# A change to a kernel

A Trainium2 kernel in raw Bass. Each change is traced through the code before it is run; then its result is given, and at the end why.

## The inputs

From the reference program:

~~~python
kernel_name = 'mk_adj_ffn_d1_adj_r2_e9e28b'
~~~

The reference program's inputs, by name, type and shape:

~~~text
x: float32 [4096, 128]
adj: int32 [4096, 4096]
L0_gnn_weight: float32 [256, 128]
L0_gnn_bias: float32 [128]
L0_ffn_Wr: float32 [128, 8]
L0_ffn_br: float32 [8]
L0_ffn_W1: float32 [8, 128, 256]
L0_ffn_b1: float32 [8, 256]
L0_ffn_W2: float32 [8, 256, 128]
L0_ffn_b2: float32 [8, 128]
L0_ffn_gamma: float32 [128]
L0_ffn_beta: float32 [128]
~~~

## The kernel

This version passes the check below.

~~~python
import math
from contextlib import ExitStack
import concourse.bass as bass
from concourse import mybir
from concourse.alu_op_type import AluOpType as ALU
F32 = mybir.dt.float32
F32R = mybir.dt.float32r
F16 = mybir.dt.float16
I32 = mybir.dt.int32
U32 = mybir.dt.uint32
ACT = mybir.ActivationFunctionType
AX = mybir.AxisListType
def gnn_moe_kernel(nc, x, adj, gnn_weight, gnn_bias, Wr, br, W1, b1, W2, b2, gamma, beta, out):
    P = 128
    Q, L = 4, 32
    N, D = x.shape
    E, _, F = W1.shape
    T = N // P
    QS = N // Q
    EPS = 1e-5
    CAPACITY = float(math.ceil(N * 1.25 / E))
    TOPK = 2
    NC = F // P
    HC = TOPK * NC
    TC = 4
    NF = T // TC
    FW = TC * P
    LAST = T - 1
    SLOTS = 8
    DW = 2 * D + 1
    FILL, WARM = 6, 22
    with ExitStack() as ctx:
        def sb(name, shape, dt=F32):
            return ctx.enter_context(nc.sbuf_tensor(name, shape, dt))
        def sem(name):
            return ctx.enter_context(nc.semaphore(name))
        adj_16 = [sb(f"adj_16_{s}", [P, Q, QS], F16) for s in range(SLOTS)]
        adj_t = [sb(f"adj_t{s}", [P, T // 2, P, 2], F16) for s in range(4)]
        y_parts = sb("y_parts", [P, T, DW], F16)
        x_res = sb("x_res", [P, T, D])
        xs = sb("xs", [P, T, D])
        xn_hi = sb("xn_hi", [P, T * P], F32R)
        xn_lo = sb("xn_lo", [P, T * P], F32R)
        w1_hi = sb("w1_hi", [P, TOPK * F], F32R)
        w1_lo = sb("w1_lo", [P, TOPK * F], F32R)
        b1_rows = sb("b1_rows", [E * NC, P])
        b1_all = sb("b1_all", [P, E * NC])
        wg = sb("wg", [P, 2, D])
        bg_all = sb("bg_all", [P, D])
        wr = sb("wr", [P, E])
        br_all = sb("br_all", [P, E])
        gamma_all = sb("gamma_all", [P, D])
        beta_all = sb("beta_all", [P, D])
        ident = sb("ident", [P, P])
        avg = sb("avg", [P, P])
        neg_half = sb("neg_half", [P, 8])
        eps_const = sb("eps_const", [P, 2])
        ones_col = sb("ones_col", [P, 1])
        col_sum = sb("col_sum", [P, NF])
        bn6 = sb("bn6", [P, T, 6])
        mv1 = sb("mv1", [P, T, 2])
        rstd1 = sb("rstd1", [P, T])
        bn6b = sb("bn6b", [P, 2, 6])
        mv2 = sb("mv2", [P, T, 2])
        var2 = sb("var2", [P, 1])
        rstd2 = sb("rstd2", [P, T])
        rdeg = sb("rdeg", [P, 2])
        scale_16 = sb("scale_16", [P, 1], F16)
        scale_32 = sb("scale_32", [P, 2])
        (LOGITS, NEG_MAX_1, EXP_1, SUM_1, INV_SUM, WEIGHTS_1, WR_MEAN, INV_LOAD, SCALED, NEG_MAX_2, EXP_2, SUM_2,
         WEIGHTS_2, TOP, NEG_MAX_3, EXP_3, SUM_3, SCALE, TOP_WEIGHTS, REST_SUM, WR_SUMS, WR_REST, UNREAD) = range(23)
        route = sb("route", [P, 23, E])
        top_idx = sb("top_idx", [P, 8], U32)
        b1_sel = sb("b1_sel", [P, TOPK, NC])
        b2_sel = sb("b2_sel", [P, D])
        was_16 = [adj_16[s][:, :, :].rearrange("p m s -> p (m s)").bitcast(F32) for s in range(SLOTS)]
        was_turned = [adj_t[s][:, :, :, :].rearrange("p b r e -> p (b r e)").bitcast(F32) for s in range(2)]
        w2_sel = was_16[5][:, 0:HC * D].rearrange("p (k d) -> p k d", k=HC)
        hid = [[was_turned[s][:, k * FW:(k + 1) * FW] for k in range(HC)] for s in range(2)]
        w1_all = was_16[0]
        w2_all = was_16[1].rearrange("p (k d) -> p k d", k=E * NC)
        b2_all = was_16[2][:, 0:E * D]
        x_turned = [xs[:, s * TC:(s + 1) * TC, :].rearrange("p t d -> p (t d)") for s in range(2)]
        w_squared = xs[:, 2 * TC, :]
        def slots(home, n, tiles):
            return [was_16[home][:, n * FW + s * tiles * D:n * FW + (s + 1) * tiles * D]
                    .rearrange("p (t d) -> p t d", t=tiles) for s in range(2)]
        skip, ysum, centred = slots(3, 0, TC), slots(3, 2, 2), slots(3, 3, 2)
        result = [slots(4, s, 2) for s in range(2)]
        bn6c = [sb(f"bn6c{h}", [P, 2, 6]) for h in range(2)]
        mv3 = [sb(f"mv3_{h}", [P, 2, 2]) for h in range(2)]
        var3 = [sb(f"var3_{h}", [P, 2]) for h in range(2)]
        rstd3 = [sb(f"rstd3_{h}", [P, 2]) for h in range(2)]
        bank = [ctx.enter_context(nc.psum_tensor(f"bank{i}", [P, 512], F32)) for i in range(8)]
        p_agg = [bank[s][:, 0:DW] for s in range(4)]
        p_wmean, p_wsq = bank[0][:, 0:2 * D], bank[1][:, 0:D]
        p_turn = [bank[4], bank[5]]
        p_col, p_logit, p_b1 = bank[7][:, 0:1], bank[7][:, 8:8 + E], bank[7][:, P:P + E * NC]
        p_y = [[bank[4 + 2 * s + h][:, 0:2 * P] for h in range(2)] for s in range(2)]
        def p_lin(t, part):
            g, j = t // TC, t % TC
            home = (bank[6], bank[7], bank[2], bank[3])[2 * (g % 2) + j // 2]
            c = (j % 2) * 2 * D + part * D
            return home[:, c:c + D]
        x_in = [sem(f"x_in{h}") for h in range(2)]
        wg_in = sem("wg_in")
        weights_in = sem("weights_in")
        consts_set = sem("consts_set")
        late_in = sem("late_in")
        adj_in = [[sem(f"adj_in{s}_{k}") for k in range(Q)] for s in range(SLOTS)]
        pool_step = sem("pool_step")
        wmean_done = sem("wmean_done")
        wc_done = sem("wc_done")
        wsq_done = sem("wsq_done")
        wsq_summed = sem("wsq_summed")
        wsq_max = sem("wsq_max")
        inv_rms = sem("inv_rms")
        scale_done = sem("scale_done")
        w_scaled = sem("w_scaled")
        scale_spread = sem("scale_spread")
        bn1_done = sem("bn1_done")
        stats1_done = sem("stats1_done")
        rstd1_done = sem("rstd1_done")
        xt_done = sem("xt_done")
        xt_copied = sem("xt_copied")
        lin_done = sem("lin_done")
        y_hi_done = sem("y_hi_done")
        y_lo_done = sem("y_lo_done")
        self_added = sem("self_added")
        bias_added = sem("bias_added")
        turned = sem("turned")
        agg_done = sem("agg_done")
        rdeg_done = sem("rdeg_done")
        hi_added = sem("hi_added")
        x2_done = sem("x2_done")
        bn2_done = sem("bn2_done")
        stats2_done = sem("stats2_done")
        var2_done = sem("var2_done")
        rstd2_done = sem("rstd2_done")
        norm2_done = sem("norm2_done")
        beta_added = sem("beta_added")
        xnt_done = sem("xnt_done")
        xnt_copied = sem("xnt_copied")
        xn_lo_done = sem("xn_lo_done")
        w1_ready = sem("w1_ready")
        b1_ready = sem("b1_ready")
        chain = sem("chain")
        col_summed = sem("col_summed")
        wr_scaled = sem("wr_scaled")
        b1_turned = sem("b1_turned")
        b1_kept = sem("b1_kept")
        logits_done = sem("logits_done")
        exp_asked = sem("exp_asked")
        exp_done = sem("exp_done")
        sel_done = sem("sel_done")
        hid_mm_done = sem("hid_mm_done")
        gelu_done = sem("gelu_done")
        y_mm_done = sem("y_mm_done")
        skip_done = sem("skip_done")
        ysum_done = sem("ysum_done")
        bn3_done = sem("bn3_done")
        stats3_done = sem("stats3_done")
        var3_done = sem("var3_done")
        rstd3_done = sem("rstd3_done")
        centred_done = sem("centred_done")
        result_done = sem("result_done")
        stored = [[sem(f"stored{s}_{h}") for h in range(2)] for s in range(2)]
        x_q = x.rearrange("(q h b a e) f -> h q a b (e f)", q=Q, h=2, a=L, e=2)
        out_t = out.rearrange("(q b a e) f -> b e q a f", q=Q, a=L, e=2)
        adj_v = adj.rearrange("(m b c e) (q s) -> b e q c m s", m=Q, c=L, e=2, q=Q)
        block = ctx.enter_context(nc.Block())
        def load_x(queue, h, q):
            queue.dma_start(x_res[L * q:L * q + L, h * T // 2:(h + 1) * T // 2, :], x_q[h, q]).then_inc(x_in[h], 16)
        @block.sync
        def _(sp):
            for h in range(2):
                for q in range(2):
                    load_x(sp, h, q)
            for dst, src in (
                    (bg_all[:, :], gnn_bias.partition_broadcast(P)),
                    (wr[:, :], Wr),
                    (br_all[:, :], br.partition_broadcast(P)),
                    (gamma_all[:, :], gamma.partition_broadcast(P)),
                    (beta_all[:, :], beta.partition_broadcast(P)),
                    (b1_rows[:, :], b1.rearrange("e (c f) -> (e c) f", c=NC))):
                sp.dma_start(dst, src).then_inc(weights_in, 16)
            sp.wait_ge(turned, 4 * (T - SLOTS + 2))
            sp.dma_start(w1_all.rearrange("d (e f) -> d e f", e=E), W1.rearrange("e d f -> d e f"))\
              .then_inc(late_in, 16)
            sp.dma_start(w2_all, W2.rearrange("e (c f) d -> f (e c) d", c=NC)).then_inc(late_in, 16)
            sp.wait_ge(turned, 4 * (T - SLOTS + 3))
            sp.dma_start(b2_all, b2.rearrange("e d -> (e d)").partition_broadcast(P)).then_inc(late_in, 16)
            for p in range(2 * NF):
                s, h = p // 2 % 2, p % 2
                for t in range(2):
                    sp.wait_ge(result_done, 2 * p + t + 1)
                    sp.dma_start(out_t[p, t], result[s][h][:, t, :]).then_inc(stored[s][h], 16)
            for s in range(2):
                for h in range(2):
                    sp.wait_ge(stored[s][h], 16 * NF)
        @block.scalar
        def _(act):
            act.dma_start(wg[:, :, :], gnn_weight.rearrange("(h f) o -> f h o", h=2)).then_inc(wg_in, 16)
            for h in range(2):
                for q in range(2, Q):
                    load_x(act, h, q)
            def copy_xt(g):
                act.wait_ge(xt_done, g + 1)
                if g >= 2:
                    act.wait_ge(lin_done, TC * (g - 1))
                act.activation(x_turned[g % 2], p_turn[g % 2][:, :], ACT.Copy).then_inc(xt_copied, 1)
            def high_y(g):
                act.wait_ge(rstd1_done, g + 1)
                for t in range(TC * g, TC * g + TC):
                    act.wait_ge(lin_done, t // 2 * 2 + 2)
                    act.activation(y_parts[:, t, 0:D], p_lin(t, 0), ACT.Copy, scale=rstd1[:, t:t + 1])\
                       .then_inc(y_hi_done, 1)
            def keep_high(g):
                act.wait_ge(xnt_done, TC * g + TC)
                act.activation(xn_hi[:, g * FW:(g + 1) * FW], p_turn[g % 2][:, :], ACT.Copy,
                               accum_out=col_sum[:, g:g + 1]).then_inc(xnt_copied, 1)
            copy_xt(0)
            for g in range(1, NF + 1):
                if g < NF:
                    copy_xt(g)
                high_y(g - 1)
            for g in range(NF - 1):
                keep_high(g)
            act.wait_ge(xnt_done, T)
            act.activation(xn_hi[:, (NF - 1) * FW:NF * FW], p_turn[(NF - 1) % 2][:, :], ACT.Copy).then_inc(xnt_copied, 1)
            act.wait_ge(exp_asked, 1)
            act.activation(route[:, EXP_1, :], route[:, LOGITS, :], ACT.Exp, bias=route[:, NEG_MAX_1, 0:1],
                           accum_out=route[:, SUM_1, 0:1]).then_inc(exp_done, 1)
            act.wait_ge(exp_asked, 2)
            act.activation(route[:, EXP_2, :], route[:, SCALED, :], ACT.Exp, bias=route[:, NEG_MAX_2, 0:1],
                           accum_out=route[:, SUM_2, 0:1]).then_inc(exp_done, 1)
            act.wait_ge(exp_asked, 3)
            act.activation(route[:, EXP_3, 0:TOPK], route[:, TOP, 0:TOPK], ACT.Exp, bias=route[:, NEG_MAX_3, 0:1],
                           accum_out=route[:, SUM_3, 0:1]).then_inc(exp_done, 1)
            act.activation(route[:, UNREAD, 0:1], neg_half[:, 0:1], ACT.Gelu)
            for f in range(NF):
                for k in range(HC):
                    if f == 0 and k % NC == 0:
                        act.wait_ge(b1_ready, k // NC + 1)
                    act.wait_ge(hid_mm_done, HC * f + k + 1)
                    if k == 0 and f >= 2:
                        act.wait_ge(y_mm_done, TC * f - TC)
                    act.activation(hid[f % 2][k], bank[k][:, :], ACT.Gelu,
                                   bias=b1_sel[:, k // NC, k % NC:k % NC + 1]).then_inc(gelu_done, 1)
        @block.gpsimd
        def _(pool):
            pool.memset(avg[:, :], 1.0 / P).then_inc(consts_set, 1)
            pool.memset(ident[:, :], 0.0).then_inc(pool_step, 1)
            pool.wait_ge(pool_step, 1)
            pool.affine_select(out=ident[:, :], in_=ident[:, :], compare_op=ALU.not_equal, fill=1.0, base=0,
                               pattern=[[-1, P]], channel_multiplier=1).then_inc(consts_set, 1)
            pool.memset(neg_half[:, :], -0.5).then_inc(consts_set, 1)
            pool.memset(eps_const[:, :], EPS).then_inc(consts_set, 1)
            pool.memset(ones_col[:, :], 1.0).then_inc(consts_set, 1)
            def load(i):
                s = i % SLOTS
                if i >= SLOTS:
                    pool.wait_ge(turned, 4 * (i - SLOTS) + 4)
                for q in (0, 2, 1, 3):
                    pool.dma_start(adj_16[s][L * q:L * q + L, :, :], adj_v[i // 2, i % 2, q]).then_inc(adj_in[s][q], 16)
            for i in range(4):
                load(i)
            pool.wait_ge(consts_set, 5)
            pool.wait_ge(wsq_max, 1)
            pool.tensor_tensor(scale_32[:, 1:2], scale_32[:, 0:1], neg_half[:, 0:1], ALU.pow).then_inc(inv_rms, 1)
            def first_deviations(g):
                r = rstd1[:, TC * g:TC * g + TC]
                pool.wait_ge(stats1_done, TC * g + TC)
                pool.tensor_scalar(r, mv1[:, TC * g:TC * g + TC, 1], EPS, None, ALU.add).then_inc(pool_step, 1)
                pool.wait_ge(pool_step, 2 + g)
                pool.tensor_tensor(r, r, neg_half[:, 0:TC], ALU.pow).then_inc(rstd1_done, 1)
            for g in range(2):
                first_deviations(g)
            pool.wait_ge(scale_done, 1)
            pool.tensor_copy(y_parts[:, :, 2 * D:DW], scale_16[:, :].unsqueeze(1).broadcast_to([P, T, 1]))\
                .then_inc(scale_spread, 1)
            for g in range(2, NF):
                first_deviations(g)
                if g % 2 == 0 or g == NF - 1:
                    load(3 + (g + 1) // 2)
            pool.wait_ge(weights_in, 16 * 6)
            for g in range(NF):
                pool.wait_ge(self_added, TC * g + TC)
                pool.tensor_tensor(x_res[:, TC * g:TC * g + TC, :], x_res[:, TC * g:TC * g + TC, :],
                                   bg_all[:, :].unsqueeze(1).broadcast_to([P, TC, D]), ALU.add).then_inc(bias_added, 1)
                if g == 2 or g == 4:
                    load(SLOTS + g // 2 - 1)
            def inverse_deviation(i):
                pool.wait_ge(stats2_done, i + 1)
                if i >= 1:
                    pool.wait_ge(rstd2_done, i)
                pool.tensor_tensor(var2[:, :], mv2[:, i, 1:2], eps_const[:, 0:1], ALU.add).then_inc(var2_done, 1)
                pool.wait_ge(var2_done, i + 1)
                pool.tensor_tensor(rstd2[:, i:i + 1], var2[:, :], neg_half[:, 0:1], ALU.pow).then_inc(rstd2_done, 1)
            def add_beta(i):
                pool.wait_ge(norm2_done, i + 1)
                pool.tensor_tensor(x_res[:, i, :], x_res[:, i, :], beta_all[:, :], ALU.add).then_inc(beta_added, 1)
            for i in range(T):
                inverse_deviation(i)
                if i + 2 + SLOTS < T:
                    load(i + 2 + SLOTS)
                if i >= 1:
                    add_beta(i - 1)
            add_beta(LAST)
            def skips(f):
                pool.tensor_tensor(skip[f % 2], xs[:, TC * f:TC * f + TC, :],
                                   b2_sel[:, :].unsqueeze(1).broadcast_to([P, TC, D]), ALU.add)\
                    .then_inc(skip_done, 1)
            def rstds(p, h):
                pool.wait_ge(stats3_done, 2 * p + 2)
                pool.tensor_tensor(var3[h][:, :], mv3[h][:, :, 1], eps_const[:, :], ALU.add).then_inc(var3_done, 1)
                pool.wait_ge(var3_done, p + 1)
                pool.tensor_tensor(rstd3[h][:, :], var3[h][:, :], neg_half[:, 0:2], ALU.pow)\
                    .then_inc(rstd3_done, 1)
            pool.wait_ge(sel_done, 1)
            skips(0)
            skips(1)
            for f in range(NF):
                for h in range(2):
                    rstds(2 * f + h, h)
                if f + 2 < NF:
                    pool.wait_ge(ysum_done, 2 * f + 2)
                    skips(f + 2)
        @block.vector
        def _(dve):
            def stats1(g):
                for t in range(TC * g, TC * g + TC):
                    dve.bn_stats(bn6[:, t, :], x_res[:, t, :]).then_inc(bn1_done, 1)
                for t in range(TC * g, TC * g + TC):
                    dve.wait_ge(bn1_done, t + 1)
                    dve.bn_aggr(mv1[:, t, :], bn6[:, t, :]).then_inc(stats1_done, 1)
            dve.wait_ge(wmean_done, 1)
            dve.tensor_tensor(wg[:, :, :].rearrange("p h o -> p (h o)"), wg[:, :, :].rearrange("p h o -> p (h o)"),
                              p_wmean, ALU.subtract).then_inc(wc_done, 1)
            dve.wait_ge(wc_done, 1)
            dve.tensor_tensor(w_squared, wg[:, 0, :], wg[:, 0, :], ALU.mult).then_inc(wsq_done, 1)
            dve.wait_ge(x_in[0], 16 * Q)
            stats1(0)
            dve.wait_ge(wsq_summed, 1)
            dve.reduce_max(scale_32[:, 0:1], p_wsq, AX.X).then_inc(chain, 1)
            dve.wait_ge(chain, 1)
            dve.tensor_scalar(scale_32[:, 0:1], scale_32[:, 0:1], 1e-30, None, ALU.add).then_inc(wsq_max, 1)
            stats1(1)
            dve.wait_ge(inv_rms, 1)
            dve.tensor_scalar(scale_32[:, 1:2], scale_32[:, 1:2], 312.5, 60000.0, ALU.mult, ALU.min).then_inc(chain, 1)
            dve.wait_ge(chain, 2)
            dve.tensor_scalar(scale_16[:, :], scale_32[:, 1:2], 6.2e-5, None, ALU.max).then_inc(scale_done, 1)
            dve.wait_ge(scale_done, 1)
            dve.tensor_copy(scale_32[:, 0:1], scale_16[:, :]).then_inc(chain, 1)
            dve.wait_ge(chain, 3)
            dve.tensor_scalar(wg[:, 0, :], wg[:, 0, :], scale_32[:, 0:1], None, ALU.mult).then_inc(w_scaled, 1)
            for g in range(2, NF):
                if g == NF // 2:
                    dve.wait_ge(x_in[1], 16 * Q)
                stats1(g)
            def turn(i, m):
                if m == 0:
                    for q in range(Q):
                        dve.wait_ge(adj_in[i % SLOTS][q], 16 * (i // SLOTS + 1))
                if i >= 4:
                    dve.wait_ge(agg_done, i - 3)
                dve.transpose(
                    adj_t[i % 4][:, :, m * L:m * L + L, :].rearrange("p b r e -> p b (r e)").bitcast(U32),
                    adj_16[i % SLOTS][:, m, :].bitcast(U32)).then_inc(turned, 1)
            def own_and_low_y(g):
                dve.wait_ge(rstd1_done, g + 1)
                for t in range(TC * g, TC * g + TC):
                    dve.wait_ge(y_hi_done, t // 2 * 2 + 2)
                    dve.scalar_tensor_tensor(y_parts[:, t, D:2 * D], p_lin(t, 0), rstd1[:, t:t + 1],
                                             y_parts[:, t, 0:D], ALU.mult, ALU.subtract).then_inc(y_lo_done, 1)
                    dve.scalar_tensor_tensor(x_res[:, t, :], p_lin(t, 1), rstd1[:, t:t + 1], x_res[:, t, :],
                                             ALU.mult, ALU.add).then_inc(self_added, 1)
            for g in range(NF):
                own_and_low_y(g)
                for m in range(2):
                    turn(g // 2, 2 * (g % 2) + m)
            def add_high(i):
                dve.wait_ge(agg_done, i + 1)
                dve.reciprocal(rdeg[:, i % 2:i % 2 + 1], p_agg[i % 4][:, 2 * D:DW]).then_inc(rdeg_done, 1)
                dve.wait_ge(bias_added, i // TC + 1)
                dve.wait_ge(rdeg_done, i + 1)
                dve.scalar_tensor_tensor(x_res[:, i, :], p_agg[i % 4][:, 0:D], rdeg[:, i % 2:i % 2 + 1],
                                         x_res[:, i, :], ALU.mult, ALU.add).then_inc(hi_added, 1)
            def add_low(i):
                dve.wait_ge(hi_added, i + 1)
                dve.scalar_tensor_tensor(x_res[:, i, :], p_agg[i % 4][:, D:2 * D], rdeg[:, i % 2:i % 2 + 1],
                                         x_res[:, i, :], ALU.mult, ALU.add).then_inc(x2_done, 1)
            def stats2(i):
                dve.wait_ge(x2_done, i + 1)
                if i >= 2:
                    dve.wait_ge(stats2_done, i - 1)
                dve.bn_stats(bn6b[:, i % 2, :], x_res[:, i, :]).then_inc(bn2_done, 1)
            def aggregate_stats(i):
                dve.wait_ge(bn2_done, i + 1)
                dve.bn_aggr(mv2[:, i, :], bn6b[:, i % 2, :]).then_inc(stats2_done, 1)
            def normalise(i):
                dve.wait_ge(rstd2_done, i + 1)
                dve.wait_ge(stats2_done, i + 1)
                dve.tensor_scalar(xs[:, i, :], x_res[:, i, :], mv2[:, i, 0:1], rstd2[:, i:i + 1],
                                  ALU.subtract, ALU.mult).then_inc(norm2_done, 1)
            def low_part(g):
                dve.wait_ge(xnt_copied, g + 1)
                dve.tensor_tensor(xn_lo[:, g * FW:(g + 1) * FW], p_turn[g % 2][:, :],
                                  xn_hi[:, g * FW:(g + 1) * FW].bitcast(F32), ALU.subtract).then_inc(xn_lo_done, 1)
            for i in range(2, T + 2):
                if TC <= i < T:
                    turn(i, 0)
                    turn(i, 1)
                add_high(i - 2)
                if TC <= i < T:
                    turn(i, 2)
                    turn(i, 3)
                add_low(i - 2)
                stats2(i - 2)
                if i >= 3:
                    normalise(i - 3)
                aggregate_stats(i - 2)
                if i == 7:
                    dve.wait_ge(b1_turned, 1)
                    dve.tensor_copy(b1_all[:, :], p_b1).then_inc(b1_kept, 1)
                if i >= 10 and i % TC == 2 and i < T:
                    low_part(i // TC - 2)
                if i == 20:
                    dve.wait_ge(weights_in, 16 * 6)
                    dve.tensor_scalar(route[:, WR_MEAN, :], wr[:, :], float(P) / N, None, ALU.mult).then_inc(chain, 1)
            normalise(LAST)
            links = [4]
            def link(ins):
                links[0] += 1
                ins.then_inc(chain, 1)
                dve.wait_ge(chain, links[0])
            def row(i, n=E):
                return route[:, i, 0:n]
            dve.wait_ge(chain, 4)
            dve.wait_ge(xnt_copied, NF - 1)
            link(dve.reduce_sum(row(REST_SUM, 1), col_sum[:, 0:NF - 1], AX.X))
            link(dve.tensor_scalar(row(WR_REST), row(WR_MEAN), row(REST_SUM, 1), None, ALU.mult))
            dve.wait_ge(col_summed, 1)
            dve.scalar_tensor_tensor(row(WR_SUMS), row(WR_MEAN), p_col, row(WR_REST), ALU.mult, ALU.add).then_inc(wr_scaled, 1)
            low_part(NF - 2)
            dve.wait_ge(logits_done, 1)
            link(dve.tensor_tensor(row(LOGITS), p_logit, br_all[:, :], ALU.add))
            dve.reduce_max(row(NEG_MAX_1, 1), row(LOGITS), AX.X, negate=True).then_inc(exp_asked, 1)
            low_part(NF - 1)
            dve.wait_ge(exp_done, 1)
            link(dve.reciprocal(row(INV_SUM, 1), row(SUM_1, 1)))
            link(dve.tensor_scalar(row(WEIGHTS_1), row(EXP_1), row(INV_SUM, 1), None, ALU.mult))
            link(dve.reciprocal(row(INV_LOAD), row(WEIGHTS_1)))
            link(dve.tensor_scalar(row(SCALE), row(INV_LOAD), CAPACITY / N, 1.0, ALU.mult, ALU.min))
            link(dve.tensor_tensor(row(SCALED), row(WEIGHTS_1), row(SCALE), ALU.mult))
            dve.reduce_max(row(NEG_MAX_2, 1), row(SCALED), AX.X, negate=True).then_inc(exp_asked, 1)
            dve.wait_ge(exp_done, 2)
            link(dve.reciprocal(row(INV_SUM, 1), row(SUM_2, 1)))
            link(dve.tensor_scalar(row(WEIGHTS_2), row(EXP_2), row(INV_SUM, 1), None, ALU.mult))
            link(dve.max(row(TOP), row(WEIGHTS_2)))
            link(dve.max_index(top_idx[:, :], row(TOP), row(WEIGHTS_2)))
            dve.tensor_scalar(row(NEG_MAX_3, 1), row(TOP, 1), -1.0, None, ALU.mult).then_inc(exp_asked, 1)
            dve.wait_ge(late_in, 48)
            dve.wait_ge(b1_kept, 1)
            chosen = []
            for k in range(TOPK):
                chosen.append(dve.value_load(top_idx[0:1, k:k + 1], min_val=0, max_val=E - 1))
                dve.tensor_copy(w1_hi[:, k * F:k * F + F], w1_all[:, bass.ds(chosen[k] * F, F)]).then_inc(w1_ready, 1)
                dve.tensor_copy(b1_sel[:, k, :], b1_all[:, bass.ds(chosen[k] * NC, NC)]).then_inc(b1_ready, 1)
                dve.wait_ge(w1_ready, 2 * k + 1)
                dve.tensor_tensor(w1_lo[:, k * F:k * F + F], w1_all[:, bass.ds(chosen[k] * F, F)],
                                  w1_hi[:, k * F:k * F + F].bitcast(F32), ALU.subtract).then_inc(w1_ready, 1)
            dve.wait_ge(exp_done, 3)
            link(dve.reciprocal(row(INV_SUM, 1), row(SUM_3, 1)))
            link(dve.tensor_scalar(row(TOP_WEIGHTS, TOPK), row(EXP_3, TOPK), row(INV_SUM, 1), None, ALU.mult))
            for k in range(TOPK):
                dve.tensor_scalar(w2_sel[:, NC * k:NC * k + NC, :], w2_all[:, bass.ds(chosen[k] * NC, NC), :],
                                  route[:, TOP_WEIGHTS, k:k + 1], None, ALU.mult)
            link(dve.tensor_scalar(b2_sel[:, :], b2_all[:, bass.ds(chosen[0] * D, D)], route[:, TOP_WEIGHTS, 0:1], None,
                                   ALU.mult))
            dve.scalar_tensor_tensor(b2_sel[:, :], b2_all[:, bass.ds(chosen[1] * D, D)], route[:, TOP_WEIGHTS, 1:2],
                                     b2_sel[:, :], ALU.mult, ALU.add).then_inc(sel_done, 1)
            def add_up(f, h):
                dve.wait_ge(y_mm_done, f * TC + 2 * h + 2)
                dve.wait_ge(skip_done, f + 1)
                dve.tensor_tensor(ysum[h], p_y[f % 2][h].rearrange("p (t d) -> p t d", t=2),
                                  skip[f % 2][:, 2 * h:2 * h + 2, :], ALU.add).then_inc(ysum_done, 1)
            def statistics(f, h):
                dve.wait_ge(ysum_done, f * 2 + h + 1)
                for t in range(2):
                    dve.bn_stats(bn6c[h][:, t, :], ysum[h][:, t, :]).then_inc(bn3_done, 1)
            def centre(f, h):
                for t in range(2):
                    dve.bn_aggr(mv3[h][:, t, :], bn6c[h][:, t, :]).then_inc(stats3_done, 1)
                dve.wait_ge(stats3_done, f * 4 + 2 * h + 2)
                for t in range(2):
                    dve.scalar_tensor_tensor(centred[h][:, t, :], ysum[h][:, t, :], mv3[h][:, t, 0:1],
                                             gamma_all[:, :], ALU.subtract, ALU.mult).then_inc(centred_done, 1)
            def emit(f, h, t):
                dve.wait_ge(rstd3_done, f * 2 + h + 1)
                dve.wait_ge(centred_done, f * 4 + 2 * h + 2)
                if f >= 2:
                    dve.wait_ge(stored[f % 2][h], f // 2 * 32)
                dve.scalar_tensor_tensor(result[f % 2][h][:, t, :], centred[h][:, t, :], rstd3[h][:, t:t + 1],
                                         x_res[:, f * TC + 2 * h + t, :], ALU.mult, ALU.add).then_inc(result_done, 1)
            dve.wait_ge(beta_added, T)
            for f in range(NF):
                for h in range(2):
                    before = (f, 0) if h == 1 else (f - 1, 1)
                    add_up(f, h)
                    statistics(f, h)
                    if f >= 1 or h == 1:
                        emit(*before, 0)
                    dve.wait_ge(bn3_done, f * 4 + 2 * h + 2)
                    if f >= 1 or h == 1:
                        emit(*before, 1)
                    centre(f, h)
            emit(NF - 1, 1, 0)
            emit(NF - 1, 1, 1)
        @block.tensor
        def _(pe):
            pe.wait_ge(wg_in, 16)
            pe.wait_ge(consts_set, 5)
            pe.matmul(p_wmean, avg[:, :], wg[:, :, :].rearrange("p h o -> p (h o)"), start=True, stop=True)\
              .then_inc(wmean_done, 1)
            def turn_x(g):
                if g % (NF // 2) == 0:
                    pe.wait_ge(x_in[g // (NF // 2)], 16 * Q)
                if g >= 2:
                    pe.wait_ge(xt_copied, g - 1)
                for j in range(TC):
                    mm = pe.transpose(p_turn[g % 2][:, j * P:j * P + P], x_res[:, TC * g + j, :], ident[:, :])
                mm.then_inc(xt_done, 1)
            def linear(g):
                pe.wait_ge(xt_copied, g + 1)
                if g >= 2:
                    pe.wait_ge(self_added, TC * (g - 1))
                for j in range(TC):
                    t = TC * g + j
                    home = (bank[6], bank[7], bank[2], bank[3])[2 * (g % 2) + j // 2]
                    pe.matmul(home[:, (j % 2) * 2 * D:(j % 2 + 1) * 2 * D], x_turned[g % 2][:, j * P:j * P + P],
                              wg[:, :, :].rearrange("p h o -> p (h o)"), start=True, stop=True).then_inc(lin_done, 1)
            turn_x(0)
            pe.wait_ge(wsq_done, 1)
            pe.matmul(p_wsq, avg[:, :], w_squared, start=True, stop=True).then_inc(wsq_summed, 1)
            turn_x(1)
            pe.wait_ge(w_scaled, 1)
            for g in range(NF):
                linear(g)
                if g + 2 < NF:
                    turn_x(g + 2)
            def aggregate(i):
                pe.wait_ge(turned, 4 * i + 4)
                if i >= 4:
                    pe.wait_ge(x2_done, i - 3)
                for t in range(T):
                    mm = pe.matmul(p_agg[i % 4], adj_t[i % 4][:, t // 2, :, t % 2], y_parts[:, t, :],
                                   start=(t == 0), stop=(t == T - 1))
                mm.then_inc(agg_done, 1)
            def turn_xn(i):
                pe.wait_ge(norm2_done, i + 1)
                g, j = i // TC, i % TC
                if g >= 2 and j == 0:
                    pe.wait_ge(xn_lo_done, g - 1)
                pe.transpose(p_turn[g % 2][:, j * P:j * P + P], xs[:, i, :], ident[:, :]).then_inc(xnt_done, 1)
            def sum_up_last():
                for j in range(TC):
                    pe.wait_ge(norm2_done, T - TC + j + 1)
                    mm = pe.matmul(p_col, xs[:, T - TC + j, :], ones_col[:, :], start=(j == 0), stop=(j == TC - 1))
                mm.then_inc(col_summed, 1)
            def keep_busy(products):
                for i in range(products):
                    pe.matmul(bank[0][:, 0:2 * P], y_parts[:, i, 0:P], y_parts[:, i, 0:2 * P], start=True, stop=True)
            pe.wait_ge(y_lo_done, T)
            pe.wait_ge(self_added, T)
            pe.wait_ge(scale_spread, 1)
            for i in range(T):
                aggregate(i)
                if i == 1:
                    pe.wait_ge(weights_in, 16 * 6)
                    pe.transpose(p_b1, b1_rows[:, :], ident[0:E * NC, 0:E * NC]).then_inc(b1_turned, 1)
                if i >= 4:
                    turn_xn(i - 4)
            for i in range(T - 4, T - 1):
                turn_xn(i)
            keep_busy(FILL)
            sum_up_last()
            turn_xn(LAST)
            pe.wait_ge(wr_scaled, 1)
            pe.matmul(p_logit, avg[:, :], route[:, WR_SUMS, :], start=True, stop=True).then_inc(logits_done, 1)
            keep_busy(WARM)
            def hidden(f, j):
                pe.wait_ge(xn_lo_done, f + 1)
                for k in range(j * NC, j * NC + NC):
                    if f == 0 and k % NC == 0:
                        pe.wait_ge(w1_ready, 2 * j + 2)
                    if f >= 1:
                        pe.wait_ge(gelu_done, HC * f - HC + k + 1)
                    ks, cols = slice(k * P, k * P + P), slice(f * FW, (f + 1) * FW)
                    pe.matmul(bank[k][:, :], w1_hi[:, ks], xn_hi[:, cols], start=True, stop=False)
                    pe.matmul(bank[k][:, :], w1_hi[:, ks], xn_lo[:, cols], start=False, stop=False)
                    pe.matmul(bank[k][:, :], w1_lo[:, ks], xn_hi[:, cols], start=False, stop=True)\
                        .then_inc(hid_mm_done, 1)
            def combine(f, h):
                s = f % 2
                if f >= 2:
                    pe.wait_ge(ysum_done, f * 2 + (h - 3))
                pe.wait_ge(gelu_done, HC * f + HC)
                for t in range(2 * h, 2 * h + 2):
                    for k in range(HC):
                        mm = pe.matmul(p_y[s][h][:, t % 2 * P:t % 2 * P + P], hid[s][k][:, t * P:t * P + P],
                                       w2_sel[:, k, :], start=(k == 0), stop=(k == HC - 1))
                    mm.then_inc(y_mm_done, 1)
            for j in range(TOPK):
                hidden(0, j)
            hidden(1, 0)
            hidden(1, 1)
            pe.wait_ge(sel_done, 1)
            combine(0, 0)
            combine(0, 1)
            for f in range(1, NF - 1):
                for h in range(2):
                    hidden(f + 1, h)
                    combine(f, h)
            combine(NF - 1, 0)
            combine(NF - 1, 1)
_INS = ['x', 'adj', 'L0_gnn_weight', 'L0_gnn_bias', 'L0_ffn_Wr', 'L0_ffn_br', 'L0_ffn_W1', 'L0_ffn_b1',
        'L0_ffn_W2', 'L0_ffn_b2', 'L0_ffn_gamma', 'L0_ffn_beta']
_OUTS = [((4096, 128), 'float32')]
def kernel(**inputs):
    import numpy as _np
    import concourse.bacc as _bacc
    from concourse import mybir as _mybir
    from concourse.bass_utils import run_bass_kernel_spmd as _run
    nc = _bacc.Bacc("TRN2", target_bir_lowering=False, num_devices=1, dynamic_dma_scratch_size=8192)
    arrays, args = {}, []
    for name in _INS:
        a = _np.ascontiguousarray(inputs[name])
        arrays[f"in_{name}_dram"] = a
        args.append(nc.dram_tensor(f"in_{name}_dram", a.shape, _mybir.dt.from_np(a.dtype), kind="ExternalInput").ap())
    for i, (shape, dtype) in enumerate(_OUTS):
        dt = _mybir.dt.from_np(_np.dtype(dtype))
        args.append(nc.dram_tensor(f"out_{i}_dram", shape, dt, kind="ExternalOutput").ap())
    gnn_moe_kernel(nc, *args)
    r = _run(nc, [arrays], core_ids=[0])
    return r.results[0]["out_0_dram"]
~~~

## The check

Each version is built for the chip and then run in the instruction-level simulator with its race detector on. The run must end, and the outputs must be finite and agree with the reference within bounds. A version can fail by a data race, a semaphore race, a deadlock, NaN or inf, wrong values, a read of memory that it has not written, or a refusal by the build. The simulator fills memory that was never written with NaN and refuses most reads of bytes that still belong to an earlier tile.

## Change 1, to the kernel above

~~~diff
--- before.py
+++ after.py
@@ -106,7 +106,9 @@
         wg_in = sem("wg_in")
         weights_in = sem("weights_in")
         consts_set = sem("consts_set")
-        late_in = sem("late_in")
+        w1_in = sem("w1_in")
+        w2_in = sem("w2_in")
+        b2_in = sem("b2_in")
         adj_in = [[sem(f"adj_in{s}_{k}") for k in range(Q)] for s in range(SLOTS)]
         pool_step = sem("pool_step")
         wmean_done = sem("wmean_done")
@@ -184,12 +186,14 @@
                     (beta_all[:, :], beta.partition_broadcast(P)),
                     (b1_rows[:, :], b1.rearrange("e (c f) -> (e c) f", c=NC))):
                 sp.dma_start(dst, src).then_inc(weights_in, 16)
+            for q in range(Q):
+                sp.wait_ge(adj_in[LAST % SLOTS][q], 16 * (T // SLOTS))
             sp.wait_ge(turned, 4 * (T - SLOTS + 2))
             sp.dma_start(w1_all.rearrange("d (e f) -> d e f", e=E), W1.rearrange("e d f -> d e f"))\
-              .then_inc(late_in, 16)
-            sp.dma_start(w2_all, W2.rearrange("e (c f) d -> f (e c) d", c=NC)).then_inc(late_in, 16)
+              .then_inc(w1_in, 16)
+            sp.dma_start(w2_all, W2.rearrange("e (c f) d -> f (e c) d", c=NC)).then_inc(w2_in, 16)
             sp.wait_ge(turned, 4 * (T - SLOTS + 3))
-            sp.dma_start(b2_all, b2.rearrange("e d -> (e d)").partition_broadcast(P)).then_inc(late_in, 16)
+            sp.dma_start(b2_all, b2.rearrange("e d -> (e d)").partition_broadcast(P)).then_inc(b2_in, 16)
             for p in range(2 * NF):
                 s, h = p // 2 % 2, p % 2
                 for t in range(2):
@@ -460,7 +464,7 @@
             link(dve.max(row(TOP), row(WEIGHTS_2)))
             link(dve.max_index(top_idx[:, :], row(TOP), row(WEIGHTS_2)))
             dve.tensor_scalar(row(NEG_MAX_3, 1), row(TOP, 1), -1.0, None, ALU.mult).then_inc(exp_asked, 1)
-            dve.wait_ge(late_in, 48)
+            dve.wait_ge(w1_in, 16)
             dve.wait_ge(b1_kept, 1)
             chosen = []
             for k in range(TOPK):
@@ -473,9 +477,11 @@
             dve.wait_ge(exp_done, 3)
             link(dve.reciprocal(row(INV_SUM, 1), row(SUM_3, 1)))
             link(dve.tensor_scalar(row(TOP_WEIGHTS, TOPK), row(EXP_3, TOPK), row(INV_SUM, 1), None, ALU.mult))
+            dve.wait_ge(w2_in, 16)
             for k in range(TOPK):
                 dve.tensor_scalar(w2_sel[:, NC * k:NC * k + NC, :], w2_all[:, bass.ds(chosen[k] * NC, NC), :],
                                   route[:, TOP_WEIGHTS, k:k + 1], None, ALU.mult)
+            dve.wait_ge(b2_in, 16)
             link(dve.tensor_scalar(b2_sel[:, :], b2_all[:, bass.ds(chosen[0] * D, D)], route[:, TOP_WEIGHTS, 0:1], None,
                                    ALU.mult))
             dve.scalar_tensor_tensor(b2_sel[:, :], b2_all[:, bass.ds(chosen[1] * D, D)], route[:, TOP_WEIGHTS, 1:2],
~~~

### Trace

1. The diff, hunk by hunk.
   - Semaphores: `late_in` is replaced by `w1_in`, `w2_in` and `b2_in`.
   - SP: four new waits on `adj_in[LAST % SLOTS][q]` stand before the existing `turned` wait. The three late loads now increment three separate semaphores. Their destinations are unchanged: `w1_all` (slot 0), `w2_all` (slot 1), `b2_all` (first half of slot 2).
   - DVE: `dve.wait_ge(late_in, 48)` becomes `dve.wait_ge(w1_in, 16)`.
   - DVE: `dve.wait_ge(w2_in, 16)` comes before the two `w2_sel` products, and `dve.wait_ge(b2_in, 16)` before the first `b2_sel` product.

2. Constants. The output is 4096 by 128, so N = 4096, D = 128, T = 32, NF = 8 and LAST = 31. One adj slot holds 4 * 1024 fp16 = 8192 bytes per partition, or 2048 fp32. No tensor changes, so SBUF and PSUM use stays the same. Semaphores grow by two. `adj_in` has 32, `stored` 4 and `x_in` 2, and the single names are about 65, so the total is near 105, under the 256 the Trainium skill's overview gives.

3. Can the new SP wait ever be met? `adj_in[31 % 8][q]` is slot 7, and the threshold is 16 * (32 // 8) = 64. Slot 7 receives strips 7, 15, 23 and 31, each adding 16 per q, so the total is exactly 64. Are all four issued?
   - Pool issues `load(0..3)` first.
   - In the `g in range(2, NF)` loop, g = 2, 4, 6, 7 give `3 + (g + 1) // 2` = 4, 5, 6, 7.
   - In the bias loop, g = 2 and 4 give 8 and 9.
   - In the last loop, i = 0..21 give 10..31.

   Strip 31 is issued at i = 21. The count reaches 64 on all four semaphores of q.

4. Does issuing strip 31 depend on something SP does after the new wait? `load(31)` waits `turned` >= 4 * 23 + 4 = 96. The Pool loop before it waits `stats2_done` >= 22 and `norm2_done`, which come from DVE and PE work on earlier strips. From SP, that work needs only `x_in` and `weights_in`, and both sets of DMAs are issued above the new waits. The late weights are not read until DVE has left its aggregation loop. SP's output stores need `result_done`, which comes far later still. No cycle forms. The existing `turned` >= 104 wait needs strips 0 to 25, which DVE turns without any later help from SP.

5. Can a mixture of slot 7 increments meet 64 early? The Trainium skill's DMA page warns that two DMAs in flight on one semaphore can let a threshold pass before the earlier one lands. Strip 15 waits `turned` >= 4 * 7 + 4 = 32, so strip 7 was turned, and turning it waited for 16 on each q. Strip 23 waits 64, which puts it after strip 15 landed. Strip 31 waits 96, which puts it after strip 23 landed at 48. Only one DMA per semaphore is in flight, and 64 is the final total anyway. A second waiter on SP consumes nothing, and no clear exists. DVE's own wait for strip 31 is also 16 * 4 = 64. Each increment and each wait pair up uniquely.

6. Do the late loads still overwrite only dead strips? Slot 0 was last used by strip 24, read by turns up to `turned` = 100. Slot 1 was last used by strip 25, up to 104. SP waits 4 * (32 - 8 + 2) = 104 before both DMAs. Slot 2 was last used by strip 26, up to 108, and the wait 4 * 27 = 108 still precedes the b2 load. The new waits are additional and replace none of these. The old adj DMAs into these slots landed before DVE turned them.

7. First consumer: w1. After `dve.wait_ge(w1_in, 16)` the k loop reads `w1_all` at `chosen[k] * F`, and later `w1_all` again for `w1_lo`. That semaphore has one DMA, and the skill's DMA page states that the full 16 means the data has landed. The loop also reads `b1_all`, covered by `b1_kept` >= 1, and `top_idx`, covered by its `link`. It reads neither slot 1 nor slot 2. Could the w2 or b2 DMA, perhaps still in flight, touch what this loop touches? They write slots 1 and 2, while the loop writes `w1_hi`, `w1_lo` and `b1_sel`, which are separate tensors. No overlap.

8. Second consumer: w2. Both k trips of `w2_sel[...] = w2_all[...]` follow `dve.wait_ge(w2_in, 16)`, which stands outside and before the loop. The destination `w2_sel` is slot 5, last holding strip 29, whose DMA landed and which DVE turned earlier. The `exp_done` >= 3 wait and the two links between do not mention w2. Covered.

9. Third consumer: b2. `b2_all` is read twice, by the linked `tensor_scalar` with `chosen[0]` and by the `scalar_tensor_tensor` with `chosen[1]`. Both come after `dve.wait_ge(b2_in, 16)`. The second also follows the link through `chain`. The link count is untouched, since no `link` call is added or removed.

10. Did another engine rely on the old 48 through DVE? PE's `hidden` waits `w1_ready` and reads `w1_hi` and `w1_lo`; it now may start before w2 and b2 land. It writes `bank[k]` for k = 0..3 and reads own buffers, so no late DMA meets it. ACT writes `hid` in `adj_t[0]` and `adj_t[1]`, dead after PE's aggregates, which precede `hidden` on PE. `combine` reads `w2_sel` after `sel_done`, and that increment is on the last `b2_sel` instruction, now behind all three DMA waits. Pool's `skips` writes slot 3 only after `sel_done`. ysum, centred and result, in slots 3 and 4, also follow. No dependent loses its edge.

11. Is any reference to `late_in` left? It occurred in the declaration, in three increments and in one wait, and the diff replaces all five. New names are declared before the blocks, and `LAST`, `SLOTS`, `T` and `Q` are in scope inside the SP function.

12. Weighing. The arithmetic is untouched, so the values should stay as they were. The riskiest new access is the `w1_all` read while the w2 and b2 loads may be in flight; it is closed by `dve.wait_ge(w1_in, 16)` on a semaphore with one producer and by disjoint slots. The riskiest new wait, slot 7 at 64, is closed by the four loads ending at i = 21. The forecast is a pass.

Verdict before the run: it passes the check (chance of passing: 96 in 100).

### Result

The version passed the check. It also gave the right result on a Trainium2 chip.

## Why change 1 passed

A near version failed with a data race:

~~~text
RaceCondition: Single-core race (core 0)
WRITE(adj_16_0) without proper synchronization with prior op READ(adj_16_0) which is DVE instruction #370, but this WRITE is only synchronized with DVE instructions through #369. The current op is SDMA packets on HWDGE queue of SP (qSPDynamicHW) engines 0,1,2,3,4,5,6,7,8,9,10,11,12,13,14,15 (#10 on engine 0).
Prior Instruction I-1687 : DVE StreamTranspose wait:S[agg_done]>=21 out=[dt.uint32@adj_t0_set:[[2048, 128], [128, 16], [1, 32]]] in=[dt.uint32@adj_16_0_set:[[2048, 128], [1, 512]]]  update:S[turned]++1
[cut]
~~~

From that version to this one:

~~~diff
--- before.py
+++ after.py
@@ -107,5 +107,7 @@
         weights_in = sem("weights_in")
         consts_set = sem("consts_set")
-        late_in = sem("late_in")
+        w1_in = sem("w1_in")
+        w2_in = sem("w2_in")
+        b2_in = sem("b2_in")
         adj_in = [[sem(f"adj_in{s}_{k}") for k in range(Q)] for s in range(SLOTS)]
         pool_step = sem("pool_step")
@@ -187,9 +189,10 @@
             for q in range(Q):
                 sp.wait_ge(adj_in[LAST % SLOTS][q], 16 * (T // SLOTS))
+            sp.wait_ge(turned, 4 * (T - SLOTS + 2))
             sp.dma_start(w1_all.rearrange("d (e f) -> d e f", e=E), W1.rearrange("e d f -> d e f"))\
-              .then_inc(late_in, 16)
-            sp.dma_start(w2_all, W2.rearrange("e (c f) d -> f (e c) d", c=NC)).then_inc(late_in, 16)
+              .then_inc(w1_in, 16)
+            sp.dma_start(w2_all, W2.rearrange("e (c f) d -> f (e c) d", c=NC)).then_inc(w2_in, 16)
             sp.wait_ge(turned, 4 * (T - SLOTS + 3))
-            sp.dma_start(b2_all, b2.rearrange("e d -> (e d)").partition_broadcast(P)).then_inc(late_in, 16)
+            sp.dma_start(b2_all, b2.rearrange("e d -> (e d)").partition_broadcast(P)).then_inc(b2_in, 16)
             for p in range(2 * NF):
                 s, h = p // 2 % 2, p % 2
@@ -462,5 +465,5 @@
             link(dve.max_index(top_idx[:, :], row(TOP), row(WEIGHTS_2)))
             dve.tensor_scalar(row(NEG_MAX_3, 1), row(TOP, 1), -1.0, None, ALU.mult).then_inc(exp_asked, 1)
-            dve.wait_ge(late_in, 48)
+            dve.wait_ge(w1_in, 16)
             dve.wait_ge(b1_kept, 1)
             chosen = []
@@ -475,7 +478,9 @@
             link(dve.reciprocal(row(INV_SUM, 1), row(SUM_3, 1)))
             link(dve.tensor_scalar(row(TOP_WEIGHTS, TOPK), row(EXP_3, TOPK), row(INV_SUM, 1), None, ALU.mult))
+            dve.wait_ge(w2_in, 16)
             for k in range(TOPK):
                 dve.tensor_scalar(w2_sel[:, NC * k:NC * k + NC, :], w2_all[:, bass.ds(chosen[k] * NC, NC), :],
                                   route[:, TOP_WEIGHTS, k:k + 1], None, ALU.mult)
+            dve.wait_ge(b2_in, 16)
             link(dve.tensor_scalar(b2_sel[:, :], b2_all[:, bass.ds(chosen[0] * D, D)], route[:, TOP_WEIGHTS, 0:1], None,
                                    ALU.mult))
~~~

The place most easily broken is the reuse of adjacency slots 0 and 1 for `w1_all` and `w2_all`. Slot 0 last holds strip 24, slot 1 strip 25. Their turns bring `turned` to 100 and 104, so `sp.wait_ge(turned, 4 * (T - SLOTS + 2))`, which is 104, protects both loads. The 108 wait protects `b2_all` in slot 2.

The added `adj_in` waits cannot replace the 104. They prove that strip 31 has landed, and `load(31)` itself waits only for `turned` >= 96, the end of strip 23. The near version had only those waits before the W1 load. The message names a write to `adj_16_0` by the SP queue against DVE instruction #370, I-1687, a StreamTranspose that waits `agg_done` >= 21. By `dve.wait_ge(agg_done, i - 3)` that is strip 24, and SP is ordered only through #369. Of the lines that differ, the one that orders this write is the `turned` wait; the split of `late_in` does not touch it. The W2 load lacked it too; its race is not run.

On the readers' side, each new semaphore has one DMA, and `w1_in`, `w2_in` and `b2_in` reach 16 before the matching reads. The deciding rule, that every reader must finish before the overwrite, comes from the code and the message. The Trainium skill's DMA page adds that the full 16 means all data has landed, and that the wait is done by the issuing sequencer.

The trace in hindsight. The forecast was right. Step 6 decided it: slot 0 read up to 100, slot 1 up to 104, slot 2 up to 108, with the 104 and 108 waits kept. Steps 7 to 9 close the readers. Step 12 ranks the `w1_all` read as riskiest, but step 6 had closed the overwrite that the near version failed on.

False, without effect on the verdict: step 2, "the single names are about 65" and "the total is near 105". The single names are 62, and with 32, 4 and 2 the total is 100.

The passing run settles the cycle doubt of step 4. No step rested on left-out lines.

To carry over. When a wait is added before a DMA that reuses a buffer, check that a wait on the last reader of the old contents still stands: the arrival of a later strip proves only the reads that Pool had waited for, by this or an earlier wait, when it issued that strip's load, here 96 of the 104 turns needed.
